# A change to a kernel

A Trainium2 kernel in raw Bass. Each change is traced through the code before it is run; then its result is given, and at the end why.

## The inputs

The reference program's inputs, by name, type and shape:

~~~text
x: float32 [12500, 64]
src: int32 [400000]
dst: int32 [400000]
edge_attr_16: float32 [400000, 16]
edge_type_16: int32 [400000]
edge_weight1: float32 [400000, 1]
L0_gnn_W: float32 [64, 128]
L0_gnn_b: float32 [64]
L1_gnn_W: float32 [4, 16, 64]
L1_gnn_W_edge: float32 [4, 16, 16]
L1_gnn_a: float32 [4, 48]
L1_gnn_ln_scale: float32 [64]
L1_gnn_ln_bias: float32 [64]
L2_gnn_weight: float32 [16, 64, 64]
L3_gnn_W: float32 [2, 64]
L3_gnn_a: float32 [2, 128]
~~~

## The kernel

This version passes the check below. Parts that the changes do not touch are left out, as marked.

~~~python
from contextlib import ExitStack
import concourse.bass as bass
from concourse import mybir
ALU = mybir.AluOpType
ACT = mybir.ActivationFunctionType
AX = mybir.AxisListType
F32 = mybir.dt.float32
BF16 = mybir.dt.bfloat16
I32 = mybir.dt.int32
U32 = mybir.dt.uint32
P = 128
NODES, EDGES, D = 12500, 400000, 64
ETYPES, EDIM, HEADS, HF = 16, 16, 4, 16
HEADS3 = 2
TILES = EDGES // P
WINS = -(-NODES // P)
NPAD = WINS * P
TAIL = NODES - (WINS - 1) * P
U, RINGS = 8, 4
STEPS = 3232
CHUNKS = -(-STEPS // P)
REAL = TILES + WINS - 1
GROUPS = STEPS // U
TURNS = GROUPS // RINGS
assert TILES * P == EDGES and STEPS >= REAL and CHUNKS % 2 == 0 and GROUPS * U == STEPS and TURNS * RINGS == GROUPS
# ... lines 26 to 34 left out
        self.eng, self.sem, self.base, self.n = eng, sem, 0, 0
# ... lines 36 to 46 left out
def alone(eng):
    eng.nop(nofuse=True)
# ... lines 49 to 87 left out
class NodeProducts:
    QUAD, PAIR = 4, 2 * D
    def __init__(self, nc, m, x, weight, b, ctx):
# ... lines 91 to 96 left out
        self.ps, self.pm = [ctx.enter_context(nc.psum_tensor(f"np_{n}", [P, 512], F32)) for n in ("turned_ps", "made_ps")]
        self.s_set, self.s_in, self.s_w, self.s_turned, self.s_xT, self.s_mm, self.s_made = [m.sem(f"np_{n}") for n in (
# ... lines 99 to 131 left out
    def spread(self, act):
        act.wait_ge(self.s_w, 1)
        for t, w in enumerate((self.m.w_own, self.m.w_mean)):
            for h in range(2):
                rows = slice(h * D, (h + 1) * D)
                ins = act.copy(w[rows, h * D:(h + 1) * D], self.ps[rows, t * D:(t + 1) * D])
        ins.then_inc(self.s_w, 1)
    def multiply(self, pe, g):
# ... lines 140 to 155 left out
        ins.then_inc(self.s_mm, 1)
    def copy(self, act, g):
        n = self.wins(g) // 2
        act.wait_ge(self.s_turned, g + 1)
        if g >= 1:
            act.wait_ge(self.s_mm, g)
        act.copy(self.xT[:, 0:n, :], self.ps[:, 0:n * P].rearrange("p (i q) -> p i q", q=P)).then_inc(self.s_xT, 1)
        act.wait_ge(self.s_mm, g + 1)
# ... lines 164 to 166 left out
def step_plan(nc, m, to, arrays, relate, pens, own=None):
    with ExitStack() as ctx:
# ... lines 169 to 171 left out
        NA, RG = len(arrays), 3
# ... lines 173 to 177 left out
        rows = [sb(f"rows{i}", [P, RG, P], a.dtype) for i, a in enumerate(arrays)]
        nums = [sb(f"num{i}", [P, 2, P]) for i in range(min(NA, 3))]
        rel, lo, key, first = sb("rel", [P, P]), sb("lo", [P, P]), sb("key", [P, 2, P]), sb("first", [P, 2, P])
# ... lines 181 to 184 left out
        s_rows = [m.sem.keep(f"pl{m.plans}_rows{r}") for r in range(RG)]
# ... lines 186 to 198 left out
        def turned(b):
            return (nums[0][:, b], first[:, b]) if relate else (nums[0][:, b],)
        @block.gpsimd
        def _(pool):
            pool.iota(kint[:], [[P, CHUNKS]], base=0, channel_multiplier=1).then_inc(s_k, 1)
            pool.wait_ge(s_plan, TILE)
            for g in range(CHUNKS):
# ... lines 206 to 209 left out
                for r, a in zip(rows, arrays):
                    pool.indirect_dma_start(r[0:n, g % RG, :], None, a.rearrange("(t p) -> t p", p=P),
                                            bass.IndirectOffsetOnAxis(m.tileq[0:n, g:g + 1], 0)).then_inc(s_rows[g % RG], 16)
        @block.vector
        def _(dve):
# ... lines 215 to 253 left out
            for g in range(CHUNKS):
                n, b = size(g), g % 2
                lc.turn(0, g, PER)
                dve.wait_ge(s_rows[g % RG], 16 * NA * (g // RG + 1))
# ... lines 258 to 261 left out
                lc(dve.tensor_copy(nums[0][0:n, b], rows[0][0:n, g % RG]))
                lc(dve.tensor_copy(nums[1][0:n, b], rows[1][0:n, g % RG]))
                if relate:
                    lc(dve.tensor_copy(nums[2][0:n, b], rows[2][0:n, g % RG]))
                    lc(dve.scalar_tensor_tensor(out=first[0:n, b], in0=nums[0][0:n, b], scalar=float(ETYPES),
# ... lines 267 to 281 left out
        def _(pe):
# ... lines 283 to 291 left out
            for g in range(CHUNKS):
# ... lines 293 to 300 left out
                if relate:
                    ins = pe.transpose(pb[:, b, 1, 0:n], rows[3][0:n, g % RG], m.ident[0:n, 0:n])
# ... lines 303 to 346 left out
            sp.wait_ge(s_moved, 16)
            sp.wait_ge(s_same, 16)
            for b in range(2):
                sp.wait_ge(s_out[b], OUTS * (CHUNKS // 2))
            sp.wait_ge(s_taba, CHUNKS)
            sp.wait_ge(s_tabb, CHUNKS)
def onehots(dve, m, oh, keys, link_to, u=U):
    for s in range(u):
        ins = dve.tensor_scalar(oh[:, s, :], m.row[:], keys[:, s:s + 1], None, ALU.is_equal)
    ins.then_inc(link_to, 1)
def turns(eng, body, n_turns=TURNS):
    for r in range(RINGS):
        body(r, r, True, False)
    with eng.Fori(1, n_turns - 1) as i:
        for r in range(RINGS):
            body(i * RINGS + r, r, False, False)
    for r in range(RINGS):
        body((n_turns - 1) * RINGS + r, r, False, True)
def after(first, back, r):
    return not (first and r < back)
def rows_in(n, r, u=U):
    return (n - r) * (u * 16 // RINGS) + u * 16
def add_to_window(dve, m, part, k, W, s_acc):
    j = dve.value_load(m.winrow[0:1, bass.ds(k, 1)], min_val=0, max_val=WINS - 1)
    there = m.acc[:, bass.ds(j, 1), 0:W].rearrange("p o w -> p (o w)")
    if not (isinstance(k, int) and k == 0):
        dve.wait_ge(s_acc, k)
    dve.tensor_tensor(there, there, part, ALU.add).then_inc(s_acc, 1)
def load_nodes(eng, x_sb, x, sem):
    full = WINS - 1
    eng.dma_start(x_sb[:, 0:full, :], x[0:full * P, :].rearrange("(j p) d -> p j d", p=P)).then_inc(sem, 16)
    eng.dma_start(x_sb[0:TAIL, full, :], x[full * P:NODES, :]).then_inc(sem, 16)
class Norm:
    def __init__(self, sb):
        self.mean, self.var, self.rstd = sb("mean", [P, WINS]), sb("var", [P, WINS]), sb("rstd", [P, WINS])
    def stats(self, dve, link, y, sq, eps):
        link(dve.reduce_sum(self.mean[:], y, AX.X))
        link(dve.tensor_scalar(self.mean[:], self.mean[:], 1.0 / D, None, ALU.mult))
        link(dve.tensor_tensor(y, y, bc(self.mean[:], 2, D), ALU.subtract))
        link(dve.tensor_tensor(sq, y, y, ALU.mult))
        link(dve.reduce_sum(self.var[:], sq, AX.X))
        link(dve.tensor_scalar(self.var[:], self.var[:], 1.0 / D, eps, ALU.mult, ALU.add))
    STATS = 6
    def root(self, act):
        return act.activation(self.rstd[:], self.var[:], ACT.Sqrt)
    def scale(self, dve, link, y):
        link(dve.reciprocal(self.rstd[:], self.rstd[:]))
        link(dve.tensor_tensor(y, y, bc(self.rstd[:], 2, D), ALU.mult))
    SCALE = 2
def put_nodes(nc, m, out):
    s_out = m.sem("nodes_out")
    with nc.Block() as block:
        @block.sync
        def _(sp):
            full = WINS - 1
            sp.dma_start(out[0:full * P, :].rearrange("(j p) d -> p j d", p=P), m.x[:, 0:full, :]).then_inc(s_out, 16)
            sp.dma_start(out[full * P:NODES, :], m.x[0:TAIL, full, :]).then_inc(s_out, 16)
            sp.wait_ge(s_out, 32)
ROW1 = D + HEADS
W1COLS = D + 2 * HEADS
HC = HF + 1
ATT = HEADS * HC + HEADS
def first_pass(nc, m, table, edge_attr, W, We, a):
    WD = D + 1
    EP, E8, CH = 125, P // EDIM, 8
    C = EDGES // E8 // EP
    N = C // CH
    assert EP * C * E8 == EDGES and N * CH == C and N + 4 < TURNS
    with ExitStack() as ctx:
        def sb(n, shape, dt=F32):
            return ctx.enter_context(nc.sbuf_tensor(f"l0_{n}", shape, dt))
        idx, key, wt = m.tab_u[:, 0], m.tab_f[:, 0], m.tab_f[:, 1]
        idx_st, key_st, w_st = sb("idx_st", [P, RINGS, U], U32), sb("key_st", [P, RINGS, U]), sb("w_st", [P, RINGS, U])
        rows, msg, oh = sb("rows", [P, RINGS, U, D]), sb("msg", [P, 2, U, WD]), sb("oh", [P, 2, U, P])
        w_sb, we_sb, we8, acol = sb("w", [D, 2 * D]), sb("we", [D, EDIM]), sb("we8", [D, E8, EDIM]), sb("acol", [D, 3])
        start, off, inside = sb("start", [P, E8]), sb("off", [P, E8]), sb("inside", [P, E8])
        a3, ve, bd = sb("a3", [D, 3, HEADS]), sb("ve", [P, HEADS]), sb("bd", [P, E8, HEADS])
        ea, eaT = sb("ea", [EP, 2, CH, P]), sb("eaT", [P, 2, CH, EP])
        se = sb("se", [EP, 2, CH * E8 * HEADS])
        ps = ctx.enter_context(nc.psum_tensor("l0_ps", [P, 2, U, P], F32))
# ... lines 427 to 434 stand in the diff
        s_ea = [m.sem(f"es_in{b}") for b in range(2)]
        s_rows = [m.sem.keep(f"l0_rows_in{r}") for r in range(RINGS)]
        ea_v = edge_attr.rearrange("(p c e) i -> p c (e i)", p=EP, e=E8)
        block = ctx.enter_context(nc.Block())
        def passes(eng, group, scores):
            def turn(i, b):
                for r in range(RINGS):
                    group(i * RINGS + r, r)
                scores(i, b)
            for i in range(4):
                turn(i, i % 2)
            with eng.Fori(2, N // 2) as k:
                turn(k * 2, 0)
                turn(k * 2 + 1, 1)
            for i in range(N, N + 4):
                turn(i, i % 2)
            with eng.Fori(N + 4, TURNS - 1) as i:
                for r in range(RINGS):
                    group(i * RINGS + r, r)
            for r in range(RINGS):
                group((TURNS - 1) * RINGS + r, r)
        def among(i, back):
            return not isinstance(i, int) or 0 <= i - back < N
        @block.sync
        def _(sp):
            for h in range(2):
                sp.dma_start(w_sb[:, h * D:(h + 1) * D], W.rearrange("h f i -> (h f) i")).then_inc(s_w, 16)
            sp.dma_start(we_sb[:], We.rearrange("h f i -> (h f) i")).then_inc(s_w, 16)
            with nc.allow_non_contiguous_dma(reason="192 weights, once"):
                for h in range(HEADS):
                    sp.dma_start(acol[h * HF:(h + 1) * HF, :], a[h].rearrange("(t f) -> f t", f=HF)).then_inc(s_w, 16)
            for d, t in ((m.src_d, m.tab_u[:, 0]), (m.rel_d, m.tab_u[:, 1]), (m.key_d, m.tab_f[:, 0])):
                sp.dma_start(d, t).then_inc(s_kept, 16)
            sp.dma_start(m.xw[:], m.xw_d).then_inc(s_kept, 16)
            for b in range(2):
                sp.dma_start(ea[:, b], ea_v[:, b * CH:(b + 1) * CH, :]).then_inc(s_ea[b], 16)
            se_v = m.se_d.rearrange("(p c e) h -> p (c e h)", p=EP, e=E8)
            SEW = CH * E8 * HEADS
            def load(i, b):
                sp.wait_ge(s_turned, i - 1)
                sp.dma_start(ea[:, b], ea_v[:, bass.ds(i * CH, CH), :]).then_inc(s_ea[b], 16)
            def store(i, b):
                sp.wait_ge(s_se, i + 1)
                sp.dma_start(se_v[:, bass.ds(i * SEW, SEW)], se[:, b]).then_inc(s_out[b], 16)
            load(2, 0)
            load(3, 1)
            store(0, 0)
            with sp.Fori(2, N // 2) as k:
                load(k * 2, 0)
                store(k * 2 - 3, 1)
                load(k * 2 + 1, 1)
                store(k * 2 - 2, 0)
            for i in range(N - 3, N):
                store(i, i % 2)
            sp.wait_ge(s_kept, 64)
            for b in range(2):
                sp.wait_ge(s_out[b], 16 * (N // 2))
        @block.scalar
# ... lines 493 to 499 stand in the diff
                act.copy(idx_st[:, r, :], idx[:, bass.ds(n * U, U)])
                act.copy(w_st[:, r, :], wt[:, bass.ds(n * U, U)])
                act.copy(key_st[:, r, :], key[:, bass.ds(n * U, U)]).then_inc(s_staged, 1)
# ... lines 503 to 509 stand in the diff
                    ins = act.activation(msg[:, r % 2, s, 0:D], rows[:, r, s, :], ACT.Copy, scale=w_st[:, r, s:s + 1])
                ins.then_inc(s_msg, 1)
            def scores(i, b):
                if among(i, 1):
                    act.wait_ge(s_turned, i)
                    if since(i, 3):
                        act.wait_ge(s_emm, i - 2)
                    alone(act)
                    act.copy(eaT[:, 1 - b], pt[:, :, 0:EP]).then_inc(s_eaT, 1)
                if among(i, 2):
                    act.wait_ge(s_emm, i - 1)
                    if since(i, 4):
                        act.wait_ge(s_out[b], (i - 2 - b) * 8)
                    alone(act)
                    act.copy(se[:, b], po[0:EP, 0:CH * E8 * HEADS]).then_inc(s_se, 1)
            stage(0, 0)
            stage(1, 1)
            passes(act, group, scores)
        @block.gpsimd
        def _(pool):
            def body(n, r, first, last):
# ... lines 531 to 541 stand in the diff
                pe.wait_ge(s_oh, n + 1)
                pe.wait_ge(s_msg, n + 1)
                if since(n, 2):
                    pe.wait_ge(s_acc, (n - 1) * U)
                for s in range(U):
                    ins = pe.matmul(ps[:, r % 2, s, 0:WD], oh[:, r % 2, s, :], msg[:, r % 2, s, :], start=True, stop=True)
                ins.then_inc(s_mm, 1)
            def scores(i, b):
                if among(i, 1):
                    pe.wait_ge(s_eaT, i)
                    if since(i, 2):
                        pe.wait_ge(s_se, i - 1)
                    for c in range(CH):
                        ins = pe.matmul(po[0:EP, c * E8 * HEADS:(c + 1) * E8 * HEADS], eaT[:, 1 - b, c, :],
                                        bd[:].rearrange("p e h -> p (e h)"), start=True, stop=True)
                    ins.then_inc(s_emm, 1)
                if among(i, 0):
                    pe.wait_ge(s_ea[b], (i - b) * 8 + 16)
                    for c in range(CH):
                        ins = pe.transpose(pt[:, c, 0:EP], ea[:, b, c, :], m.ident[0:EP, 0:EP])
                    ins.then_inc(s_turned, 1)
            pe.wait_ge(s_dve, 7)
            pe.transpose(pw[:, 0:D], w_sb[:], m.ident[0:D, 0:D])
            pe.matmul(pw[:, D:D + 2 * HEADS], w_sb[:], a3[:, 0:2, :].rearrange("p t h -> p (t h)"), start=True, stop=True)
            pe.matmul(pw[:, 256:256 + HEADS], we8[:].rearrange("p e i -> p (e i)"), a3[:, 2, :],
                      start=True, stop=True).then_inc(s_pw, 1)
            pe.wait_ge(s_dve, 10)
            pe.wait_ge(s_ones, 2)
            passes(pe, group, scores)
        @block.vector
        def _(dve):
            def add(n, r):
                dve.wait_ge(s_mm, n + 1)
                for s in range(U):
                    add_to_window(dve, m, ps[:, r % 2, s, 0:WD], n * U + s, WD, s_acc)
            def body(n, r, first, last):
                dve.wait_ge(s_staged, n + 1)
                if after(first, 2, r):
                    dve.wait_ge(s_mm, n - 1)
                onehots(dve, m, oh[:, r % 2], key_st[:, r], s_oh)
                if after(first, 1, r):
                    add(n - 1, (r - 1) % RINGS)
            link = Link(dve, s_dve)
            dve.memset(m.acc[:], 0.0).then_inc(s_ones, 1)
            dve.memset(msg[:, :, :, D:D + 1], 1.0).then_inc(s_ones, 1)
            link(dve.tensor_scalar(start[:], m.row[:, 0:E8], float(EDIM), None, ALU.mult))
            link(dve.tensor_scalar(off[:], start[:], m.col[:, 0:1], None, ALU.subtract))
            link(dve.tensor_scalar(inside[:], off[:], 0.0, None, ALU.is_le))
            link(dve.tensor_scalar(off[:], off[:], -float(EDIM), None, ALU.is_gt))
            link(dve.tensor_tensor(inside[:], inside[:], off[:], ALU.mult))
            dve.wait_ge(s_w, 16 * (3 + HEADS))
            for t in range(3):
                ins = dve.tensor_scalar(a3[:, t, :], inside[0:D, 0:HEADS], acol[:, t:t + 1], None, ALU.mult)
            link(ins)
            link(dve.tensor_copy(we8[:], bc(we_sb[:], 1, E8)))
            dve.wait_ge(s_pw, 1)
            dve.tensor_copy(m.rhs1[0:D, 0:W1COLS], pw[0:D, 0:W1COLS])
            link(dve.tensor_copy(m.rhs1[D:2 * D, W1COLS:2 * W1COLS], pw[D:2 * D, 0:W1COLS]))
            link(dve.tensor_copy(ve[:], pw[:, 256:256 + HEADS]))
            link(dve.tensor_tensor(bd[:], bc(ve[:], 1, E8), bc(inside[:], 2, HEADS), ALU.mult))
            dve.wait_ge(s_ones, 2)
            turns(dve, body)
            add(GROUPS - 1, RINGS - 1)
            dve.wait_ge(s_acc, GROUPS * U)
PADKEY = 8589934080.0
FBITS = 12
COLS = 1 << FBITS
SLOTS = P * COLS
def network():
    for k in range(1, FBITS):
        for j in reversed(range(k)):
            yield "exchange", j, k
    for k in range(FBITS, FBITS + 8):
        yield "sides", k - FBITS, None
        for b in (6, 5):
            if b < k - FBITS:
                yield "quarters", b, None
        if k > FBITS:
            yield "lanes", None, None
            for b in reversed(range(min(5, k - FBITS))):
# ... lines 622 to 630 left out
def second_pass(nc, m, table, idx_d, src, dst):
# ... lines 632 to 634 left out
    with ExitStack() as ctx:
# ... lines 636 to 638 left out
        idx_st, key_st = sb("idx_st", [P, RINGS, U], U32), sb("key_st", [P, RINGS, U])
        rows, oh = sb("rows", [P, RINGS, U, D]), sb("oh", [P, 2, U, P])
# ... lines 641 to 643 left out
        ps = ctx.enter_context(nc.psum_tensor("l2_ps", [P, 2, U, P], F32))
        high = ctx.enter_context(nc.psum_tensor("l2_high", [P, HALF], F32))
        s_tab, s_staged, s_oh, s_mm, s_acc, s_ones = [m.sem(f"l2_{n}") for n in (
            "tables_in", "staged", "onehot_made", "summed", "added", "cleared")]
        s_keys, s_swap, s_sort, s_high, s_sorted = [m.sem(f"so_{n}") for n in ("keys_in", "swapped", "chain", "high_half", "out")]
        s_rows = [m.sem.keep(f"l2_rows_in{r}") for r in range(RINGS)]
# ... lines 650 to 652 left out
        assert SORTING < GROUPS - 2 * RINGS
# ... lines 654 to 684 left out
        def _(act):
            def stage(n, r):
                if since(n, RINGS):
                    act.wait_ge(s_rows[r], rows_in(n, r) - 16 * U)
                    act.wait_ge(s_oh, n - RINGS + 1)
                    alone(act)
                act.copy(idx_st[:, r, :], idx[:, bass.ds(n * U, U)])
                act.copy(key_st[:, r, :], key[:, bass.ds(n * U, U)]).then_inc(s_staged, 1)
# ... lines 693 to 714 left out
            def body(n, r):
                if not (isinstance(n, int) and n + 2 >= GROUPS):
# ... lines 717 to 722 left out
        def _(pool):
            def body(n, r, first, last):
                pool.wait_ge(s_staged, n + 1)
                if not first:
                    pool.wait_ge(s_mm, n - RINGS + 1)
                alone(pool)
                for s in range(U):
                    pool.indirect_dma_start(rows[:, r, s, :], None, table,
                                            bass.IndirectOffsetOnAxis(idx_st[:, r, s:s + 1], 0)).then_inc(s_rows[r], 16)
            turns(pool, body)
        @block.tensor
        def _(pe):
            def body(n, r, first, last):
                pe.wait_ge(s_oh, n + 1)
                pe.wait_ge(s_rows[r], rows_in(n, r))
                if after(first, 2, r):
                    pe.wait_ge(s_acc, (n - 1) * U)
                for s in range(U):
                    ins = pe.matmul(ps[:, r % 2, s, 0:D], oh[:, r % 2, s, :], rows[:, r, s, :], start=True, stop=True)
                ins.then_inc(s_mm, 1)
            turns(pe, body)
        @block.vector
        def _(dve):
            so = Link(dve, s_sort)
            def add(n, r):
                _, js = nc.values_load_multi_w_load_instructions(m.winrow[0:1, bass.ds(n * U, U)], [mybir.EngineType.DVE],
                                                                 min_val=0, max_val=WINS - 1)
                dve.wait_ge(s_mm, n + 1)
                for s, j in enumerate(js):
                    there = m.acc[:, bass.ds(j, 1), 0:D].rearrange("p o w -> p (o w)")
                    if since(n, 1) or s > 0:
                        dve.wait_ge(s_acc, n * U + s)
                    dve.tensor_tensor(there, there, ps[:, r % 2, s, 0:D], ALU.add).then_inc(s_acc, 1)
            def body(n, r):
                dve.wait_ge(s_staged, n + 1)
                if since(n, 2):
                    dve.wait_ge(s_mm, n - 1)
                onehots(dve, m, oh[:, r % 2], key_st[:, r], s_oh)
# ... lines 761 to 819 left out
            dve.memset(m.acc[:], 0.0).then_inc(s_ones, 1)
            dve.wait_ge(s_ones, 1)
            loop(dve, body, sort())
            add(GROUPS - 1, RINGS - 1)
            dve.wait_ge(s_acc, GROUPS * U)
def early_nodes(nc, m):
# ... lines 826 to 828 left out
    RG, PER, HANDS = 3, 9, (5, 7)
    EACH = -(-CHUNKS // (BLOCKS + 2))
    with ExitStack() as ctx:
# ... lines 832 to 836 left out
        rows, rcv = sb("rows", [P, RG, P, HEADS]), sb("rcv", [P, WINS, HEADS])
# ... lines 838 to 841 left out
        s_inv, s_agg, s_node, s_hand, s_t1, s_aT, s_m1, s_t2, s_yT, s_m2, s_tab, s_eturn, s_ef, s_split, s_kept = [m.sem(f"en_{n}") for n in (
            "inverse", "means_made", "node_chain", "act", "mean_turned", "mean_copied", "mean_product", "nodes_turned", "nodes_copied",
            "table_product", "table_made", "edges_turned", "edges_copied", "split", "kept")]
        s_rows = [m.sem.keep(f"en_rows{b}") for b in range(RG)]
# ... lines 846 to 856 left out
        def _(pool):
            for g in range(CHUNKS):
# ... lines 859 to 862 left out
                pool.indirect_dma_start(rows[0:n, g % RG].rearrange("q p h -> q (p h)"), None, se_v,
                                        bass.IndirectOffsetOnAxis(m.tileq[0:n, g:g + 1], 0)).then_inc(s_rows[g % RG], 16)
        @block.tensor
        def _(pe):
            def edges(g):
# ... lines 868 to 870 left out
                pe.wait_ge(s_rows[g % RG], 16 * (g // RG + 1))
                if g >= 1:
                    pe.wait_ge(s_ef, g)
                for k in range(HEADS):
                    ins = pe.transpose(pe_[:, k, 0:n], rows[0:n, g % RG, :, k], m.ident[0:n, 0:n])
# ... lines 876 to 991 left out
        def _(sp):
            t1 = m.t1_d.rearrange("(j p) w -> p j w", p=P)
            for b in range(BLOCKS):
                sp.wait_ge(s_node, (b + 1) * PER)
                sp.dma_start(m.x_d[:, windows(b), :], m.x[:, windows(b), :]).then_inc(s_kept, 16)
# ... lines 997 to 1000 left out
            sp.wait_ge(s_kept, 16 * BLOCKS)
# ... lines 1002 to 1008 left out
def since(n, k):
    return not isinstance(n, int) or n >= k
def attention_pass(nc, m):
    SC, SCAN, MRG = 4, 3, 6
    RUN = 1 + 2 * U
    NUM = HEADS * HC
    with ExitStack() as ctx:
# ... lines 1016 to 1018 left out
        idx_st, key_st = sb("idx_st", [P, RINGS, U], U32), sb("key_st", [P, RINGS, U])
        fresh_st = sb("fresh_st", [P, RINGS, HEADS * RUN])
        keyrow, pen = sb("keyrow", [P, RINGS, U * P], BF16), sb("pen", [U * HEADS, RINGS, P + 1])
        rows = sb("rows", [P, RINGS, U, ROW1])
# ... lines 1023 to 1041 left out
        (s_tab, s_const, s_staged, s_fresh, s_oh, s_ohT, s_recv, s_sc, s_scT, s_scan, s_back, s_ex, s_msg, s_sum, s_mrg,
         s_fac, s_carry) = [m.sem(f"gat_{n}") for n in (
            "tables_in", "constants", "staged", "fresh_staged", "onehot_made", "onehotT_made", "received", "score_chain",
            "score_turned", "scan_chain", "turned_back", "exp", "msg_made", "summed", "merge_chain", "factors", "carried")]
        s_rows = [m.sem.keep(f"gat_rows_in{r}") for r in range(RINGS)]
# ... lines 1047 to 1053 left out
        def loop(eng, body):
# ... lines 1055 to 1059 left out
            for n in range(GROUPS - RINGS, GROUPS):
# ... lines 1061 to 1066 left out
        def _(sp):
# ... lines 1068 to 1071 left out
            def put(n, r):
                sp.wait_ge(s_carry, n + 1)
                dst = m.cur_d[n] if isinstance(n, int) else m.cur_d[bass.ds(n, 1)].rearrange("o p w -> (o p) w")
                sp.dma_start(dst, cur[:, r].rearrange("p u w -> p (u w)")).then_inc(s_put[r], 16)
            def body(n, r):
# ... lines 1077 to 1081 left out
                sp.dma_start(keyrow[:, r, :], keys[bass.ds(n * (U * P), U * P)].unsqueeze(0).broadcast_to([P, U * P])).then_inc(s_load[r], 16)
                sp.dma_start(pen[:, r, :], bc(m.pen_d[bass.ds(n * U, U), :], 1, HEADS)).then_inc(s_load[r], 16)
# ... lines 1084 to 1086 left out
            for r in range(RINGS):
                put(GROUPS - RINGS + r, r)
# ... lines 1089 to 1091 left out
        def _(pool):
            def body(n, r):
                pool.wait_ge(s_staged, n + 1)
                if since(n, RINGS):
                    pool.wait_ge(s_msg, n - RINGS + 1)
                alone(pool)
                for s in range(U):
                    pool.indirect_dma_start(rows[:, r, s, :], None, m.t1_d,
                                            bass.IndirectOffsetOnAxis(idx_st[:, r, s:s + 1], 0)).then_inc(s_rows[r], 16)
            loop(pool, body)
        @block.scalar
        def _(act):
            def stage(n, r):
                if since(n, RINGS):
                    act.wait_ge(s_rows[r], rows_in(n, r) - 16 * U)
                    act.wait_ge(s_oh, n - RINGS + 1)
                    alone(act)
                act.copy(idx_st[:, r, :], idx[:, bass.ds(n * U, U)])
                act.copy(key_st[:, r, :], key[:, bass.ds(n * U, U)]).then_inc(s_staged, 1)
            def weigh(n, r):
# ... lines 1112 to 1114 left out
                if since(n, 1):
                    act.wait_ge(s_msg, n)
# ... lines 1117 to 1122 left out
            def stage_fresh(n, r):
# ... lines 1124 to 1126 left out
                act.copy(fresh_st[:, r, :].rearrange("p (h k) -> p h k", h=HEADS)[:, :, 1:RUN:2],
                         bc(fresh[:, bass.ds(n * U, U)], 1, HEADS)).then_inc(s_fresh, 1)
# ... lines 1129 to 1140 left out
            def body(n, r):
                if since(n, 3):
                    factors(*ago(n, r, 3))
                if not (isinstance(n, int) and n + 2 >= GROUPS):
# ... lines 1145 to 1155 left out
            for n in range(GROUPS, GROUPS + 3):
                factors(*ago(n, n % RINGS, 3))
                if n < GROUPS + 2:
# ... lines 1159 to 1162 left out
        def _(pe):
            def receive(n, r):
                _, js = nc.values_load_multi_w_load_instructions(m.winrow[0:1, bass.ds(n * U, U)], [mybir.EngineType.PE],
# ... lines 1166 to 1169 left out
                for s, j in enumerate(js):
                    ins = pe.matmul(pr[:, s * 3 * HEADS:(s + 1) * 3 * HEADS], ohT[:, r % 2, s, :],
                                    m.srb[:, bass.ds(j, 1), :].rearrange("p o w -> p (o w)"),
# ... lines 1173 to 1184 left out
            def sum_up(n, r):
                pe.wait_ge(s_msg, n + 1)
# ... lines 1187 to 1202 left out
            body(GROUPS, GROUPS % RINGS)
            turn_back(GROUPS - 1, RINGS - 1)
            sum_up(GROUPS - 1, RINGS - 1)
        @block.vector
        def _(dve):
            lc, ln, lm = Link(dve, s_sc), Link(dve, s_scan), Link(dve, s_mrg)
            def match(n, r):
# ... lines 1210 to 1214 left out
                dve.wait_ge(s_staged, n + 1)
                if since(n, RINGS):
                    dve.wait_ge(s_sum, n - RINGS + 1)
                dve.tensor_tensor(oh[:, r], bc(rowp, 1, U), bc(key_st[:, r, :], 2, P), ALU.is_equal).then_inc(s_oh, 1)
            def score(n, r):
                lc.turn(0, n, SC)
                dve.wait_ge(s_rows[r], rows_in(n, r))
                lc(dve.tensor_tensor(part[:], m.ef[:, bass.ds(n * U, U), :], rows[:, r, :, D:ROW1], ALU.add))
# ... lines 1223 to 1240 left out
            def message(n, r):
                dve.wait_ge(s_ex, n + 1)
                to = msg[:, r % 2, :, 0:NUM].rearrange("p u (h c) -> p u h c", h=HEADS)
                dve.tensor_tensor(to[:, :, :, 0:HF], rows[:, r, :, 0:D].rearrange("p u (h f) -> p u h f", h=HEADS),
                                  bc(exq, 3, HF), ALU.mult).then_inc(s_msg, 1)
            summed = ps[:, :, 0:NUM].rearrange("p u (h c) -> p h c u", h=HEADS)
            def merge_tops(n, r):
                lm.turn(0, n, MRG)
                dve.wait_ge(s_sum, n + 1)
                lm(dve.tensor_scalar(none[:], summed[:, :, HF, :], 0.0, -BIG, ALU.is_le, ALU.mult))
# ... lines 1251 to 1256 left out
            def merge_sums(n, r):
                lm.base, lm.n = n * MRG, 4
                dve.wait_ge(s_fac, n + 1)
                lm(dve.tensor_tensor(inc4[:, :, :, 1:U + 1], summed, bc(gain[:], 2, HC), ALU.mult))
                lm(dve.tensor_tensor_scan(tot[:], decay, inc[:], 0.0, ALU.mult, ALU.add))
                assert lm.n == MRG
            def body(n, r):
                if since(n, 2):
                    maxima(*ago(n, r, 2))
                if not (isinstance(n, int) and n >= GROUPS):
# ... lines 1267 to 1269 left out
                if since(n, 1) and not (isinstance(n, int) and n > GROUPS):
# ... lines 1271 to 1287 left out
            for n in range(GROUPS, GROUPS + 3):
                if n == GROUPS + 2:
# ... lines 1290 to 1293 left out
def middle(nc, m, ln_scale, ln_bias, weight):
# ... lines 1295 to 1298 left out
    with ExitStack() as ctx:
# ... lines 1300 to 1309 left out
        s_moves, s_at, s_vecs, s_nodes, s_act, s_turned, s_xT, s_mm, s_tab = [m.sem(f"mi_{n}") for n in (
# ... lines 1311 to 1336 left out
        def _(pool):
            pool.wait_ge(s_at, N_AT)
            for b in range(BLOCKS):
# ... lines 1340 to 1342 left out
                for k in range(BK):
                    j = b * BK + k
                    pool.indirect_dma_start(got[:, b % 2, k, :], None, m.cur_d.rearrange("n p (u w) -> (n p u) w", w=ATT),
                                            bass.IndirectOffsetOnAxis(at[:, j:j + 1], 0)).then_inc(s_got[b % 2], 16)
        @block.vector
        def _(dve):
# ... lines 1349 to 1375 left out
            for b in range(BLOCKS):
# ... lines 1377 to 1380 left out
                summed = acc4[:, :, :, HF:HC].rearrange("p j h o -> p j (h o)")
# ... lines 1382 to 1386 left out
                link(dve.tensor_scalar(none[:], summed, 0.0, -BIG, ALU.is_le, ALU.mult))
# ... lines 1388 to 1392 left out
                link(dve.tensor_tensor(den[:], summed, fac[:], ALU.mult))
# ... lines 1394 to 1419 left out
        def _(act):
# ... lines 1421 to 1429 left out
            def turn_out(j):
                act.wait_ge(s_turned, j + 1)
                if j >= 2:
                    act.wait_ge(s_mm, j - 1)
                act.copy(xT[:, j % 2, :], pt[0:D, j % 2, 0:P]).then_inc(s_xT, 1)
            def take(j):
                act.wait_ge(s_mm, j + 1)
# ... lines 1437 to 1452 left out
        def _(pe):
# ... lines 1454 to 1462 left out
            for j in range(WINS):
# ... lines 1464 to 1469 left out
                ins.then_inc(s_mm, 1)
# ... lines 1471 to 1491 left out
RW = D + HEADS3
def table_3(nc, m, W, a):
    V = 2 * HEADS3
    with ExitStack() as ctx:
# ... lines 1496 to 1502 left out
        s_w, s_v, s_xt, s_turned, s_xT, s_mm, s_tab, s_split, s_out = [m.sem(f"t3_{n}") for n in (
# ... lines 1504 to 1515 left out
        def _(pe):
            pe.wait_ge(s_v, 1)
            with pe.Fori(0, BLKS) as g:
# ... lines 1519 to 1526 left out
                ins.then_inc(s_mm, 1)
# ... lines 1528 to 1533 left out
        def _(dve):
            dve.wait_ge(s_w, 48)
            dve.tensor_tensor(v[:], aT[:], bc(wT[:], 1, 2), ALU.mult).then_inc(s_v, 1)
            def feed(g):
                dve.tensor_copy(xt[:], m.x[:, bass.ds(g * BLK, BLK), :]).then_inc(s_xt, 1)
            def take(g):
                dve.wait_ge(s_mm, g + 1)
                alone(dve)
                dve.tensor_copy(xs[:, bass.ds(g * BLK, BLK), D:D + V],
# ... lines 1543 to 1556 left out
def pass_3(nc, m):
    SC = 3
    with ExitStack() as ctx:
# ... lines 1560 to 1562 left out
        idx_st, key_st = sb("idx_st", [P, RINGS, U], U32), sb("key_st", [P, RINGS, U])
        keyrow, rows = sb("keyrow", [P, RINGS, U * P], BF16), sb("rows", [P, RINGS, U, RW])
# ... lines 1565 to 1567 left out
        ps = ctx.enter_context(nc.psum_tensor("p3_ps", [P, 2, 3, 512], F32))
        pr = ctx.enter_context(nc.psum_tensor("p3_pr", [P, 512], F32))
        rowp = ctx.enter_context(nc.psum_tensor("p3_row", [P, 512], F32))
        s_staged, s_const, s_oh, s_ohT, s_recv, s_sc, s_exp, s_msg, s_sum, s_acc = [m.sem(f"p3_{n}") for n in (
            "staged", "constants", "onehot_made", "onehotT_made", "received", "score_chain", "exp", "msg_made", "summed", "added")]
        s_rows = [m.sem.keep(f"p3_rows_in{r}") for r in range(RINGS)]
        s_load = [m.sem(f"p3_load{r}") for r in range(RINGS)]
        block = ctx.enter_context(nc.Block())
        def loop(eng, body):
# ... lines 1577 to 1581 left out
            for n in range(GROUPS - RINGS, GROUPS):
# ... lines 1583 to 1588 left out
        def _(sp):
            keys = m.keyb_d.rearrange("k p -> (k p)")
            def body(n, r):
# ... lines 1592 to 1594 left out
                sp.dma_start(keyrow[:, r, :], keys[bass.ds(n * (U * P), U * P)].unsqueeze(0).broadcast_to([P, U * P])).then_inc(s_load[r], 16)
            loop(sp, body)
        @block.gpsimd
        def _(pool):
            def body(n, r):
                pool.wait_ge(s_staged, n + 1)
                if since(n, RINGS):
                    pool.wait_ge(s_msg, n - RINGS + 1)
                alone(pool)
                for s in range(U):
                    pool.indirect_dma_start(rows[:, r, s, :], None, m.x3_d,
                                            bass.IndirectOffsetOnAxis(idx_st[:, r, s:s + 1], 0)).then_inc(s_rows[r], 16)
            loop(pool, body)
        @block.scalar
        def _(act):
            def stage(n, r):
                if since(n, RINGS):
                    act.wait_ge(s_rows[r], rows_in(n, r) - 16 * U)
                    act.wait_ge(s_oh, n - RINGS + 1)
                    alone(act)
                act.copy(idx_st[:, r, :], idx[:, bass.ds(n * U, U)])
                act.copy(key_st[:, r, :], key[:, bass.ds(n * U, U)]).then_inc(s_staged, 1)
            def weigh(n, r):
# ... lines 1618 to 1622 left out
                for s in range(U):
                    for h in range(HEADS3):
                        ins = act.activation(msg[:, r % 2, s, h * D:(h + 1) * D], rows[:, r, s, 0:D], ACT.Copy,
                                             scale=msg[:, r % 2, s, HEADS3 * D + h:HEADS3 * D + h + 1])
                ins.then_inc(s_msg, 1)
            def body(n, r):
                if not (isinstance(n, int) and n + 2 >= GROUPS):
# ... lines 1630 to 1635 left out
            weigh(GROUPS - 1, RINGS - 1)
        @block.tensor
        def _(pe):
            def receive(n, r):
                _, js = nc.values_load_multi_w_load_instructions(m.winrow[0:1, bass.ds(n * U, U)], [mybir.EngineType.PE],
# ... lines 1641 to 1644 left out
                for s, j in enumerate(js):
                    ins = pe.matmul(pr[:, s * 3 * HEADS3:(s + 1) * 3 * HEADS3], ohT[:, r % 2, s, :],
                                    m.srb3[:, bass.ds(j, 1), :].rearrange("p o w -> p (o w)"), start=True, stop=True)
                ins.then_inc(s_recv, 1)
            def sum_up(n, r):
                pe.wait_ge(s_msg, n + 1)
                pe.wait_ge(s_oh, n + 1)
                if since(n, 2):
                    pe.wait_ge(s_acc, (n - 1) * U)
# ... lines 1654 to 1661 left out
            sum_up(GROUPS - 2, RINGS - 2)
            sum_up(GROUPS - 1, RINGS - 1)
        @block.vector
        def _(dve):
            lc = Link(dve, s_sc)
            def match(n, r):
# ... lines 1668 to 1672 left out
                dve.wait_ge(s_staged, n + 1)
                if since(n, RINGS):
                    dve.wait_ge(s_sum, n - RINGS + 1)
                dve.tensor_tensor(oh[:, r], bc(rowp[:, 0:P], 1, U), bc(key_st[:, r, :], 2, P), ALU.is_equal).then_inc(s_oh, 1)
            def score(n, r):
# ... lines 1678 to 1681 left out
                dve.wait_ge(s_rows[r], rows_in(n, r))
                lc(dve.tensor_tensor(part[:], recv[:], rows[:, r, :, D:RW], ALU.add))
# ... lines 1684 to 1687 left out
            def add(n, r):
                _, js = nc.values_load_multi_w_load_instructions(m.winrow[0:1, bass.ds(n * U, U)], [mybir.EngineType.DVE],
                                                                 min_val=0, max_val=WINS - 1)
                dve.wait_ge(s_sum, n + 1)
                for s, j in enumerate(js):
                    there = m.acc[:, bass.ds(j, 1), :].rearrange("p o w -> p (o w)")
                    if since(n, 1) or s > 0:
                        dve.wait_ge(s_acc, n * U + s)
                    dve.tensor_tensor(there, there, total(r, s), ALU.add).then_inc(s_acc, 1)
# ... lines 1697 to 1706 left out
            score(GROUPS - 1, RINGS - 1)
            for k in (3, 2, 1):
                add(GROUPS - k, RINGS - k)
            dve.wait_ge(s_acc, GROUPS * U)
# ... lines 1711 to 1739 left out
def build(nc, x, src, dst, edge_attr, etype, w, W0, b0, W1, W1e, a1, s1, bb1, W2, W3, a3, out):
    with ExitStack() as ctx:
        m = Mem()
        m.sem = Semaphores(nc)
# ... lines 1744 to 1756 left out
        m.cur_d = dram("cur_d", [GROUPS, P, U * ATT])
# ... lines 1758 to 1804 left out
~~~

## The check

Each version is built for the chip and then run in the instruction-level simulator with its race detector on. The run must end, and the outputs must be finite and agree with the reference within bounds. A version can fail by a data race, a semaphore race, a deadlock, NaN or inf, wrong values, a read of memory that it has not written, or a refusal by the build. The simulator fills memory that was never written with NaN and refuses most reads of bytes that still belong to an earlier tile.

## Change 1, to the kernel above

~~~diff
--- before.py
+++ after.py
@@ -427,8 +427,8 @@
         pt = ctx.enter_context(nc.psum_tensor("l0_pt", [P, CH, P], F32))
         po = ctx.enter_context(nc.psum_tensor("l0_po", [P, 512], F32))
         pw = ctx.enter_context(nc.psum_tensor("l0_pw", [P, 512], F32))
-        s_kept, s_staged, s_oh, s_msg, s_mm, s_acc, s_ones = [m.sem(f"l0_{n}") for n in (
-            "tables_out", "staged", "onehot_made", "msg_made", "summed", "added", "cleared")]
+        s_kept, s_landed, s_staged, s_oh, s_msg, s_mm, s_acc, s_ones = [m.sem(f"l0_{n}") for n in (
+            "tables_out", "landed", "staged", "onehot_made", "msg_made", "summed", "added", "cleared")]
         s_w, s_dve, s_pw, s_turned, s_eaT, s_emm, s_se = [m.sem(f"es_{n}") for n in (
             "w_in", "chain", "w_products", "turned", "copied", "products", "scores")]
         s_out = [m.sem(f"es_out{b}") for b in range(2)]
@@ -493,7 +493,7 @@
         def _(act):
             def stage(n, r):
                 if since(n, RINGS):
-                    act.wait_ge(s_rows[r], rows_in(n, r) - 16 * U)
+                    act.wait_ge(s_landed, n - RINGS + 1)
                     act.wait_ge(s_oh, n - RINGS + 1)
                     act.wait_ge(s_msg, n - RINGS + 1)
                     alone(act)
@@ -503,7 +503,7 @@
             def group(n, r):
                 if not (isinstance(n, int) and n + 2 >= GROUPS):
                     stage(n + 2, (r + 2) % RINGS)
-                act.wait_ge(s_rows[r], rows_in(n, r))
+                act.wait_ge(s_landed, n + 1)
                 if since(n, 2):
                     act.wait_ge(s_mm, n - 1)
                 for s in range(U):
@@ -531,11 +531,17 @@
                 pool.wait_ge(s_staged, n + 1)
                 if not first:
                     pool.wait_ge(s_msg, n - RINGS + 1)
+                if after(first, 2, r):
+                    pool.wait_ge(s_rows[(r - 2) % RINGS], rows_in(n - 2, (r - 2) % RINGS))
                 alone(pool)
                 for s in range(U):
-                    pool.indirect_dma_start(rows[:, r, s, :], None, table,
-                                            bass.IndirectOffsetOnAxis(idx_st[:, r, s:s + 1], 0)).then_inc(s_rows[r], 16)
+                    signal = s_landed if s == 0 and after(first, 2, r) else None
+                    pool.indirect_dma_start(rows[:, r, s, :], None, table, bass.IndirectOffsetOnAxis(idx_st[:, r, s:s + 1], 0),
+                                            engine_sem=signal).then_inc(s_rows[r], 16)
             turns(pool, body)
+            for n in (GROUPS - 2, GROUPS - 1):
+                pool.wait_ge(s_rows[n % RINGS], rows_in(n, n % RINGS))
+                pool.nop(nofuse=True).then_inc(s_landed, 1)
         @block.tensor
         def _(pe):
             def group(n, r):
~~~

### Trace

1. Hunks in order.
 - Hunk 1 adds the semaphore `s_landed` ("l0_landed") to a list that has eight names on each side.
 - Hunk 2, Act `stage`: the wait on `s_rows[r]` at `rows_in(n, r) - 16 * U` becomes `s_landed` at `n - RINGS + 1`. The waits on `s_oh` and `s_msg` stay. It guards `idx_st`, `w_st` and `key_st` slot r.
 - Hunk 3, Act `group`: the wait on `s_rows[r]` at `rows_in(n, r)` becomes `s_landed` at `n + 1`. It guards the read of `rows[:, r]`.
 - Hunk 4, Pool `body`: it adds a wait on the ring of group n-2, and `engine_sem=signal` on the first of eight gathers. After the turns come two waits and two nops, each adding 1 to `s_landed`.
 - No buffer, shape or PSUM bank changes.

2. Constants. STEPS = 3232 and U = 8 give GROUPS = 404; RINGS = 4 gives TURNS = 101. A group adds 8 × 16 = 128 to its ring. `rows_in(n, r)` is (n - r) × 32 + 128, so group 0 ring 0 is 128 and group 402 ring 2 is 400 × 32 + 128 = 12928 = 101 × 128.

3. Do the Pool's new thresholds name group n-2?
 - First turn: `after(first, 2, r)` is false for r = 0, 1 and true for r = 2, 3. Group 2 waits ring 0 at `rows_in(0, 0)` = 128; group 3 waits ring 1 at `rows_in(1, 1)` = 128.
 - Middle turn i, r = 0: n - 2 = 4i - 2, ring 2, threshold (4i - 4) × 32 + 128 = 128i. Ring 2 has by then received groups 2, 6, ..., 4i-2, which is i groups.
 - r = 1: ring 3, (4i - 1 - 3) × 32 + 128 = 128i, the same count.
 - r = 2: ring 0, 4i × 32 + 128 = 128(i + 1), which counts group 4i.
 - r = 3: ring 1, n - 2 = 4i + 1, also 128(i + 1).
 Every threshold is the full count of issued groups in that ring, since the ring's next group is n+2 and Pool has not issued it. A later DMA's increments cannot fill the count.

4. What does a value of `s_landed` mean? Groups 0 and 1 send nothing. Group 2's first gather sends the first increment, after group 0 landed; group n's sends increment number n - 1, after group n-2 landed. Groups 2 to 403 give 402 increments. The two nops bring 404. Value n + 1 therefore says group n has landed, provided `engine_sem` adds 1 from the Pool side once that instruction has passed its waits. The name and the pairing with `.then_inc(s_rows[r], 16)` say so; the builder's own definition is not printed.

5. Could the increment overtake the wait before it? `pool.wait_ge(s_rows[...])` stands before `alone(pool)`, and that before the gather. The Pool sequencer blocks on the wait, so the gather is not dispatched earlier. In the tail, the nop is a sequencer instruction, and the Trainium skill's PSUM page warns that such an increment says nothing of engine work still in flight. Here it need not: the completion signalled is that of the DMAs, and the sequencer itself has waited for the full 128 of the group's ring, which the DMA page gives as the sign that all data has landed.

6. Tail: may the nop for 402 fire before the `engine_sem` increment of group 403's first gather? The tail wait is on ring 2 at 12928, group 402's gathers, which does not depend on group 403. If the nop came first, the value 402 would be met by it rather than by the gather's signal. Act's `group(401)` waits for 402 and reads group 401. Before issuing 403 Pool had already waited for ring 1 at `rows_in(401, 1)` = 12928, so group 401 is in memory under either order. Value 403 needs every gather signal plus one nop, and 404 needs both nops. Data is safe. Whether a detector complains depends on whether it treats both as ordered Pool increments; they come from one queue in program order, seven gathers apart.

7. Who is ordered with the reads in Act? `act.wait_ge(s_landed, n + 1)` follows a Pool increment that follows a Pool wait on the DMA's full completion. The chain is DMA, `s_rows`, Pool, `s_landed`, Act. It carries group n's eight gathers to the `act.activation(... rows[:, r, s, :] ...)` reads. PE takes `msg`, not `rows`, through `s_msg`.

8. Is the staging buffer free on reuse? `stage(4, 0)`, called from `group(2)`, waits for `s_landed` 1, `s_oh` 1 and `s_msg` 1. Value 1 means group 0's gathers have completed, hence their descriptors were read from `idx_st[:, 0]`. `w_st` is covered by `s_msg`, `key_st` by `s_oh`. For n = 403: 400, 400, 400, covering group 399 in ring 3.

9. Are the rows buffers free? Pool group n waits for `s_msg` at n - 3, so Act has read group n-4, in the same ring. Unchanged.

10. Deadlock at the start? Act stages 0 and 1, then `group(0)` runs `stage(2, 2)` with no waits, so `s_staged` reaches 3. It then waits for `s_landed` 1. Pool issues groups 0 and 1, finds 3 for group 2, has no `s_msg` wait in the first turn, waits ring 0 for 128, and signals. Act proceeds. `group(1)` stages 3 and waits for 2; Pool group 3 gives it.

11. Deadlock in the middle? Act `group(n)` stages n+2 first: it needs `s_landed` n-1 (met in `group(n-2)`), `s_msg` n-1 (own work up to n-2), and `s_oh` n-1. Then it waits for n+1, sent by Pool group n+2, which needs `s_staged` n+3 (just given), `s_msg` n-1 (met) and group n landed. `s_oh` n-1 comes from DVE body n-2, needing `s_staged` n-1, `s_mm` n-3, and earlier adds; PE group n-4 needs `s_msg` n-3 and `s_acc` (n-5) × 8. All lie behind Act's position. The lag of two in Pool matches the lead of two in staging exactly.

12. Last trips. `group(401)` stages 403 and waits for 402: Pool group 403 needs `s_staged` 404, `s_msg` 400 and ring 1 at 12928, all reachable. `group(402)` and `group(403)` stage nothing, as n + 2 >= 404, and wait for 403 and 404; the tail loop needs only issued gathers, so it runs free. The `scores` calls of Act wait on PE and DMA stores, which do not depend on Pool beyond these.

13. Do semaphores end in a settled state? Rings 0 and 1 are waited at 12928 by Pool groups 402 and 403, and rings 2 and 3 in the tail. Act waits for 404 before the block ends. The `Semaphores` class is left out; the new name matches no printed one, and one more semaphore is a small demand on the 256 on the core, of which some are reserved.

14. Weighing. No data race, lost count or wait cycle was found. The riskiest access is Act's read of `rows[:, r]` on a relayed signal; `pool.wait_ge(s_rows[(r - 2) % RINGS], rows_in(n - 2, (r - 2) % RINGS))` closes it. What remains open is how `engine_sem` is built and how the detector orders it with the tail nops. The forecast is that the version should pass.

Verdict before the run: it passes the check (chance of passing: 75 in 100).

### Result

The version failed with a semaphore race.

~~~text
SemaphoreRace: Pool (I-3698) increments semaphore 132:l0_landed from 402 to 403 and is not ordered after Activation (I-3303)'s wait for it >= 402, which can be met by Pool (I-3675) (incremented it to 402) and also by this update: on hardware the wait may pass after either.
~~~

## Trying a fix

Step 6 raised this order. Pool I-3675, the `engine_sem` update of group 403's first gather, makes 402; I-3698, the first tail nop, makes 403. The ring 2 wait does not order the nop after that update, so Activation I-3303's wait for 402 has two possible sources.

~~~diff
--- before.py
+++ after.py
@@ -542,4 +542,5 @@
             for n in (GROUPS - 2, GROUPS - 1):
                 pool.wait_ge(s_rows[n % RINGS], rows_in(n, n % RINGS))
+                pool.wait_ge(s_landed, n)
                 pool.nop(nofuse=True).then_inc(s_landed, 1)
         @block.tensor
~~~

Groups 2 to 403 send 402 increments, so the first nop now follows every one that Activation's wait for 402 counts. The second waits for 403, given by the first nop. No count changes, and no new wait cycle appears, because all 402 gather signals are already issued. One risk is a further race at the end of the block that this one hid; it looks small. Chance of passing: 88 in 100.

The patched version passed the check.

The run confirms that the added wait closes the reported race and hides no second one; the patched version was not run on a chip. It cures the fault: 402 is reached before the first nop adds to the count. The wait at 403, for the second nop, was not tested alone and may be unneeded, as one nop already follows the other. No gather is held back, since all are issued by then.

## Why change 1 failed

An increment that a wait does not count is safe if it is ordered after the wait or after the increments that the wait counted. The Trainium skill's PSUM page decides the second case: a nop is a sequencer instruction, and may fire before earlier engine work completes. The lines that build `engine_sem` are not printed; that the gather's signal is such engine work is read from its name and from the message, which gives the update to Pool I-3675. Before the change Act waited on `s_rows[r]` itself, which only the gathers raise, so no nop counted towards its waits.

On a chip the message holds: the wait may pass after either. By the printed waits the data would still be safe. Pool waited for group 401 before issuing 403, and a count of 403 needs at least one nop, which follows group 402's landing. Not run.

The trace in hindsight. Step 6 found the exact pair and asked the right question, then left it open: "Whether a detector complains depends on whether it treats both as ordered Pool increments; they come from one queue in program order". Program order does not order an engine instruction's signal before a nop's increment. Step 5 had just cited the PSUM page's warning, and applied it only to the landing of data. The check counts a semaphore race as a failure even where data is safe. Before the nop there was no wait on `s_msg` at 402 (Pool's last is at 400) and none on the gather's signal; that showed it before the run. The patched version supplies the latter.

Step 6 also says that 403 "needs every gather signal plus one nop". In the failing version 401 signals and two nops could reach it too, which is still safe for group 402. The ring thresholds of steps 2 and 3 recount correctly.

To carry over. When a change lets both engine instructions and trailing nops of one engine increment a semaphore, check that each nop's increment is ordered after the earlier signals or after the waits those signals serve. Program order on the queue does not give that order.
